# A change to a kernel

A Trainium2 kernel in raw Bass. Each change is traced through the code before it is run; then its result is given, and at the end why.

## The inputs

From the reference program:

~~~python
kernel_name = 'mk_conv_preact_d4_conv_nhwc256_r4_08f536'
~~~

The reference program's inputs, by name, type and shape:

~~~text
x: float32 [8, 16, 16, 64]
L0_conv_weight: float32 [144, 16, 16]
L0_conv_bias: float32 [16, 16]
L0_conv_gamma: float32 [16]
L0_conv_beta: float32 [16]
L0_conv_alpha: float32 [1]
L1_conv_Wq: float32 [64, 64]
L1_conv_Wk: float32 [64, 64]
L1_conv_Wv: float32 [64, 64]
L1_conv_w_lr: float32 [64]
L1_conv_w_forget: float32 [64]
L1_conv_w_eta: float32 [64]
L1_conv_w1_0: float32 [64, 128]
L1_conv_w2_0: float32 [128, 64]
L1_conv_w1_1: float32 [64, 128]
L1_conv_w2_1: float32 [128, 64]
L2_conv_W_qkv: float32 [192, 64]
L3_conv_in_w: float32 [64, 192]
L3_conv_in_b: float32 [192]
L3_conv_out_w: float32 [64, 64]
L3_conv_out_b: float32 [64]
L3_conv_gamma: float32 [64]
L3_conv_beta: float32 [64]
~~~

## The kernel

This version passes the check below. Parts that the changes do not touch are left out, as marked.

~~~python
from contextlib import ExitStack
import numpy as np
import concourse.bass as bass
from concourse import mybir
F32 = mybir.dt.float32
BF16 = mybir.dt.bfloat16
ALU = mybir.AluOpType
ACT = mybir.ActivationFunctionType
AX_X = mybir.AxisListType.X
B, H, W, C = 8, 16, 16, 64
BH, J = 2, 4
HW = H * W
POS = J * HW
NT = 2 * POS
P = 128
E1 = 128
NS = H
TOK = B * W
NK = 9
PADW = H + 6
NHD = 8
BANK = 512
GEPS = 1e-5
GC = 0.044715
GS = float(np.sqrt(2.0 / np.pi))
FILL = (1, 1, 1, 2)
POOL_SET = {"inv512": 1, "xpad": 2, "zero": 3, "bd": 10, "kv": 12, "scan": 16}
GRAD_SCALE = 2.0 / (W * C)
MAX_LR = 0.1
CONST_COLS = {}
# ... lines 31 to 37 stand in the diff
    return at
NCONST = _const_layout()
PARAM_COLS = {}
def _param_layout():
    at = 0
    for name, width in (("conv_bias", 2), ("conv_gamma", 2), ("conv_beta", 2), ("conv_alpha", 1), ("wk", P), ("wv", P),
# ... lines 44 to 50 left out
def conv_attn_scan_kernel(nc, xs_d, band_d, const_d, param_d, out_d):
    ctx = ExitStack()
    with ctx:
        def sb(name, shape):
            return ctx.enter_context(nc.sbuf_tensor(name, shape, F32))
        sems = {}
        def sem(name):
            if name not in sems:
                sems[name] = ctx.enter_context(nc.semaphore(name))
            return sems[name]
        ps = ctx.enter_context(nc.psum_tensor("ps", [P, 8, BANK], F32))
        psf = ps[:, :, :].rearrange("p b n -> p (b n)")
        const = sb("const_sb", [P, NCONST])
        param = sb("param_sb", [P, NPARAM])
        def cst(name, rows=P):
            a, b = CONST_COLS[name]
            return const[0:rows, a:b]
        def par(name):
            a, b = PARAM_COLS[name]
            return param[:, a:b]
        ident = cst("ident")
# ... lines 72 to 84 left out
        arena_att = sb("arena_att", [P, 2 * J * PADW * PADW + 2 * POS + NK * P + 2 * P])
        conv_cols, mem_cols, att_cols = carve(arena_conv), carve(arena_mem), carve(arena_att)
        xs = sb("xs_sb", [P, 2, BANK])
        sq = sb("sq", [P, 2, BANK])
# ... lines 89 to 100 left out
        xc = sb("xc", [P, POS])
        xn = sb("xn", [P, POS])
# ... lines 103 to 106 left out
        qraw = sb("qraw", [P, POS])
        nrm = sb("nrm", [P, POS])
        qt = sb("qt", [P, POS])
        kbd = sb("kbd", [P, NS * TOK])
# ... lines 111 to 142 left out
        k_inv = sb("k_inv", [P, 2 * J * BH])
        q_inv = sb("q_inv", [P, 2 * J * BH])
# ... lines 145 to 160 left out
        hf = sb("hf", [P, POS])
# ... lines 162 to 165 left out
        prod = att_cols(2, POS)
        mx = att_cols(P)
# ... lines 168 to 196 stand in the diff
            return buf_cols.rearrange("p (j g w) -> p j g w", j=J, g=BH)[64 * b2:64 * b2 + 64, :, b2, :]
        block = ctx.enter_context(nc.Block())
        @block.sync
        def _(sp):
# ... lines 201 to 204 left out
            for q in range(2):
                sp.wait_ge(sem("xo_ready"), q + 1)
                sp.dma_start(out_d[:, q, :, :], xo[:, q, :, :]).then_inc(sem("out_done"), 16)
            sp.wait_ge(sem("out_done"), 32)
        @block.gpsimd
        def _(pool):
            pool.memset(inv512[:, :], 1.0 / 512.0).then_inc(sem("pool_set"), 1)
            pool.memset(xpad[:, :, :, :], 0.0).then_inc(sem("pool_set"), 1)
            pool.memset(zero[:, :], 0.0).then_inc(sem("pool_set"), 1)
            pool.memset(kbd[:, :], 0.0).then_inc(sem("pool_set"), 1)
            pool.memset(vbd[:, :], 0.0).then_inc(sem("pool_set"), 1)
            pool.memset(h1bd[:, :], 0.0).then_inc(sem("pool_set"), 1)
            pool.memset(rbd[:, :], 0.0).then_inc(sem("pool_set"), 1)
            pool.memset(dhbd[:, :], 0.0).then_inc(sem("pool_set"), 1)
            pool.memset(r_fbd[:, :], 0.0).then_inc(sem("pool_set"), 1)
            pool.memset(u_tok[:, 1, :], 0.0).then_inc(sem("pool_set"), 1)
            pool.memset(kpad[:, :, :, :], 0.0).then_inc(sem("pool_set"), 1)
            pool.memset(vpad[:, :, :, :], 0.0).then_inc(sem("pool_set"), 1)
            pool.wait_ge(sem("q_inv"), 1)
# ... lines 224 to 227 left out
            with pool.Fori(0, NS) as t:
# ... lines 229 to 232 left out
                pool.tensor_tensor(spread_now[:, :], cst("block_j"), lrh[:, bass.ds(t, 1)].broadcast_to([P, J]),
                                   ALU.mult).then_inc(sem("keep_now"), 1)
# ... lines 235 to 239 left out
                def kept_part(m, new, done):
                    pool.wait_ge(sem(new), t + 1)
                    pool.tensor_tensor(qe[:, m, :].rearrange("p (b d) -> p b d", b=8),
                                       we[:, m, :].rearrange("p (b d) -> p b d", b=8),
                                       keep_now[:, 0:8].unsqueeze(2).broadcast_to([P, 8, C]),
                                       ALU.mult).then_inc(sem(done), 1)
# ... lines 246 to 252 left out
                pool.tensor_tensor(q10[:, :].rearrange("p (j e) -> p j e", j=J), w10[:, :].rearrange("p (j e) -> p j e", j=J),
                                   keep_now[:, 8:12].unsqueeze(2).broadcast_to([P, J, E1]),
                                   ALU.mult).then_inc(sem("q_10"), 1)
                pool.wait_ge(sem("h1_tok"), t + 1)
                pool.tensor_tensor(h1_fbd[:, :].rearrange("p (j n) -> p j n", j=J),
# ... lines 258 to 265 stand in the diff
            act.activation(sq[:, :, :], xs[:, :, :], ACT.Square).then_inc(sem("sq0"), 1)
            act.wait_ge(sem("const_in"), 16)
            act.wait_ge(sem("gvar0"), 1)
            act.activation(gst[:, 3, :], gst[:, 2, :], ACT.Sqrt, bias=cst("eps")).then_inc(sem("gstd0"), 1)
            act.wait_ge(sem("cvar"), 1)
            act.activation(csm[:, 2, :], csm[:, 1, :], ACT.Sqrt, bias=cst("eps")).then_inc(sem("cstd"), 1)
            act.wait_ge(sem("caff"), 1)
            for m in range(2):
                act.activation(relu_p[:, m, :], ps[:, m, :], ACT.Relu, bias=csm[:, 5, m:m + 1], scale=csm[:, 4, m:m + 1])
                act.activation(relu_n[:, m, :], ps[:, m, :], ACT.Relu, bias=csm[:, 7, m:m + 1],
                               scale=csm[:, 6, m:m + 1]).then_inc(sem("relu"), 1)
            act.wait_ge(sem("x1_tp"), 1)
            act.activation(xc[:, :], psf[:, 2 * BANK:4 * BANK], ACT.Copy).then_inc(sem("x1_ready"), 1)
            act.wait_ge(sem("nvar"), 1)
            act.activation(nsm[:, 2, :], nsm[:, 1, :], ACT.Sqrt, bias=cst("eps")).then_inc(sem("nstd"), 1)
# ... lines 281 to 297 stand in the diff
            for b2 in range(BH):
                act.activation(vbd[:, :].rearrange("p (t j g w) -> p g t j w", t=NS, j=J, g=BH)[64 * b2:64 * b2 + 64, b2],
                               psf[64 * b2:64 * b2 + 64, 4 * BANK:6 * BANK].rearrange("p (j t w) -> p t j w", j=J, t=NS),
                               ACT.Copy).then_inc(sem("v_ready"), 1)
            for half, bank in ((0, 6), (1, 4)):
                act.wait_ge(sem("ktok_tp"), half + 1)
                act.activation(ktok[:, half * POS:(half + 1) * POS], psf[:, bank * BANK:(bank + 2) * BANK], ACT.Copy)\
                   .then_inc(sem("ktok_ready"), 1)
            with act.Fori(0, NS) as t:
                def hidden(i, done, ready, kept):
                    act.wait_ge(sem(done), t + 1)
                    act.activation(act_u[:, i, :], ps[:, 4, P * i:P * i + P], ACT.Gelu_apprx_tanh).then_inc(sem(ready), 1)
                    act.activation(z_sq[:, i, :], ps[:, 4, P * i:P * i + P], ACT.Square)
                    act.activation(z_cp[:, i, :], ps[:, 4, P * i:P * i + P], ACT.Copy).then_inc(sem(kept), 1)
# ... lines 312 to 344 left out
            act.wait_ge(sem("nvar"), 2)
            act.activation(nsm[:, 2, :], nsm[:, 1, :], ACT.Sqrt, bias=cst("eps")).then_inc(sem("nstd"), 1)
            act.wait_ge(sem("aqkv_done"), 1)
            act.activation(aq[:, :], psf[:, 0:2 * BANK], ACT.Copy).then_inc(sem("aq_ready"), 1)
            act.wait_ge(sem("pool_set"), POOL_SET["kv"])
            act.wait_ge(sem("aqkv_done"), 3)
            act.activation(vpad[:, :, 3:3 + H, 3:3 + W], bhw(psf[:, 4 * BANK:6 * BANK], J), ACT.Copy).then_inc(sem("av_ready"), 1)
            act.wait_ge(sem("sub_ready"), 1)
            act.activation(att[:, :, :], att[:, :, :], ACT.Exp, scale=float((C // NHD) ** -0.5)).then_inc(sem("exp_done"), 1)
            act.wait_ge(sem("att_ready"), 1)
            for n in range(NK):
                if n >= 2:
                    act.wait_ge(sem("att_tp"), n - 1)
                act.activation(attx[n % 2][:, :].rearrange("p (h d) -> p h d", d=C // NHD),
                               att[:, n, :].unsqueeze(2).broadcast_to([P, P, C // NHD]), ACT.Copy).then_inc(sem("attx_ready"), 1)
# ... lines 360 to 391 stand in the diff
            def link(ins):
                linked[0] += 1
                ins.then_inc(sem("dve_link"), 1)
                dve.wait_ge(sem("dve_link"), linked[0])
# ... lines 396 to 404 left out
            dve.wait_ge(sem("pool_set"), POOL_SET["xpad"])
# ... lines 406 to 435 left out
            def group_norm(n):
# ... lines 437 to 439 left out
                for j in range(J):
                    last = dve.bn_aggr(nmv[:, j, :], nst[:, j, :])
# ... lines 442 to 448 left out
                dve.tensor_tensor(nsm[:, 1, :], nsm[:, 1, :], nsm[:, 3, :], ALU.subtract).then_inc(sem("nvar"), 1)
                dve.wait_ge(sem("nstd"), n + 1)
                link(dve.reciprocal(nsm[:, 5, :], nsm[:, 2, :]))
                for j in range(J):
                    dve.tensor_scalar(xn[:, j * HW:(j + 1) * HW], xc[:, j * HW:(j + 1) * HW], nsm[:, 0, j:j + 1],
                                      nsm[:, 5, j:j + 1], ALU.subtract, ALU.mult).then_inc(sem("xn_ready"), 1)
            dve.wait_ge(sem("x1_ready"), 1)
            group_norm(0)
            for m, new, buf in ((0, "w20_new", we), (1, "w11_new", we), (2, "q_21", qe)):
                dve.tensor_copy(buf[:, m, :].rearrange("p (b d) -> p b d", b=8),
                                par("mats_e")[:, m * C:(m + 1) * C].unsqueeze(1).broadcast_to([P, 8, C])).then_inc(sem(new), 1)
            dve.tensor_copy(w10[:, :].rearrange("p (j e) -> p j e", j=J), par("w1_0").unsqueeze(1).broadcast_to([P, J, E1]))\
               .then_inc(sem("w10_new"), 1)
            dve.wait_ge(sem("gate_sig"), 1)
# ... lines 463 to 469 stand in the diff
                            k_inv[:, :].unsqueeze(2).broadcast_to([P, 2 * J * BH, C])).then_inc(sem("k_spread"), 1)
            dve.wait_ge(sem("coef_ps"), 1)
            for i, buf in ((0, eta_e), (1, keep_e)):
                dve.tensor_copy(buf[:, :].rearrange("p (t j g) -> p g j t", t=NS, j=J),
                                ps[:, 7, 128 * i:128 * i + 128].rearrange("p (g j t) -> p g j t", g=BH, j=J))
            for i, buf in ((0, eta_d), (1, keep_d)):
                dve.tensor_copy(buf[:, :].rearrange("p (t j) -> p j t", t=NS),
                                ps[:, 7, 256 + 64 * i:320 + 64 * i].rearrange("p (j t) -> p j t", j=J))
            dve.tensor_copy(lrn[:, :], ps[:, 7, 384:384 + NS])
# ... lines 479 to 510 stand in the diff
                       .then_inc(sem(y), 1)
                def slope_1(i, t2):
                    dve.wait_ge(sem(t2), t + 1)
                    dve.scalar_tensor_tensor(z_s1[:, i, :], z_t2[:, i, :], -1.0, z_cp[:, i, :], ALU.add, ALU.mult).then_inc(sem("slope"), 1)
# ... lines 515 to 522 left out
                def by_pair(out, col, tp, done, scale):
                    dve.wait_ge(sem(tp), t + 1)
                    dve.scalar_tensor_tensor(out[:, :].rearrange("p (j n) -> p j n", j=J),
                                             ps[:, 7, col:col + P].unsqueeze(1).broadcast_to([P, J, P]), scale,
                                             cst("block_j").unsqueeze(2).broadcast_to([P, J, P]), ALU.mult, ALU.mult)\
                       .then_inc(sem(done), 1)
                def updated(m, grad, q, done):
                    dve.wait_ge(sem(grad), t + (1 if m < 3 else 2))
                    dve.wait_ge(sem(q), t + 1)
                    if m < 3:
# ... lines 533 to 539 stand in the diff
                    last = dve.tensor_tensor(halves(h1bd[:, :], b2), halves(ps[:, 5, 0:P], b2),
# ... lines 541 to 548 stand in the diff
                slope_3(0)
                dve.wait_ge(sem("h1mv"), t + 1)
                dve.wait_ge(sem("h2_ps"), t + 1)
                for b2 in range(BH):
                    last = dve.tensor_tensor(halves(rbd[:, :], b2), halves(ps[:, 5, P:2 * P], b2), halves(h1mv[:, :], b2), ALU.add)
                last.then_inc(sem("r_ready"), 1)
# ... lines 555 to 559 left out
                dve.scalar_tensor_tensor(dz[:, 1, :], z_g[:, 1, :], 1.0, ps[:, 4, 2 * P:3 * P], ALU.add, ALU.mult).then_inc(sem("dz1_ready"), 1)
                by_pair(r_fbd, 2 * P, "r_tp", "r_fbd", lrn[:, bass.ds(t, 1)])
                dve.wait_ge(sem("r_ready"), t + 1)
                dve.wait_ge(sem("dh1_ps"), t + 1)
                for b2 in range(BH):
# ... lines 565 to 571 stand in the diff
                updated(1, "g11", "q_11", "w11_new")
                updated(3, "g10", "q_10", "w10_new")
# ... lines 574 to 576 left out
            dve.tensor_tensor(we[:, 2, :], ps[:, 2, :], qe[:, 2, :], ALU.add).then_inc(sem("w21_new"), 1)
# ... lines 578 to 582 left out
            dve.tensor_scalar(wme[:, :, :], wms[:, :, :], 1.0 / B, None, ALU.mult).then_inc(sem("wm_sum"), 1)
            dve.wait_ge(sem("hf_done"), 1)
            link(dve.tensor_tensor(hf[:, :], psf[:, 4 * BANK:6 * BANK], qt[:, :], ALU.add))
            dve.tensor_tensor(xh[:, :], xc[:, :], hf[:, :], ALU.add).then_inc(sem("hf_ready"), 1)
            dve.wait_ge(sem("hf_ready"), 1)
# ... lines 588 to 598 stand in the diff
            for n in range(NK):
                if n >= 2:
                    dve.wait_ge(sem("score_done"), n - 1)
                dve.tensor_tensor(bhw(prod[:, n % 2, :], J), bhw(aq[:, :], J), shifted(kpad, n), ALU.mult).then_inc(sem("qk_ready"), 1)
            dve.wait_ge(sem("score_done"), NK)
            s_all = psf[:, 0:NK * P]
            link(dve.tensor_reduce(mx[:, :], s_all.rearrange("p (k n) -> p n k", k=NK), AX_X, ALU.max))
            dve.tensor_tensor(att[:, :, :], s_all.rearrange("p (k n) -> p k n", k=NK),
                              mx[:, :].unsqueeze(1).broadcast_to([P, NK, P]), ALU.subtract).then_inc(sem("sub_ready"), 1)
# ... lines 608 to 613 left out
            for n in range(NK):
                dve.wait_ge(sem("att_tp"), n + 1)
                if n >= 2:
                    dve.wait_ge(sem("av_done"), n - 1)
                a0 = (2 if n % 2 else 0) * BANK
                dve.tensor_tensor(bhw(prod[:, n % 2, :], J), bhw(psf[:, a0:a0 + 2 * BANK], J), shifted(vpad, n), ALU.mult)\
                   .then_inc(sem("pv_ready"), 1)
# ... lines 621 to 653 stand in the diff
            pe.wait_ge(sem("x_in"), 16)
# ... lines 655 to 657 left out
            for q in range(2):
                mm = pe.matmul(ps[:, 1, :], inv512[:, :], sq[:, q, :], start=(q == 0), stop=(q == 1))
            mm.then_inc(sem("gsum0"), 1)
            pe.wait_ge(sem("band_in"), 16)
            pe.wait_ge(sem("const_in"), 16)
            for m in range(2):
                for q in range(2):
                    pe.wait_ge(sem("xpad_ready"), q + 1)
                    for d in range(3):
                        mm = pe.matmul(ps[:, m, :], bandv[:, q, d, m, :], xpad[:, q, :, d:d + C],
# ... lines 668 to 674 left out
            for j in range(J):
                for q in range(2):
                    col = 2 * BANK + j * HW + q * P
                    mm = pe.transpose(psf[:, col:col + P], xs[:, q, j * P:(j + 1) * P], ident)
            mm.then_inc(sem("x1_tp"), 1)
            def keep_warm(bank, n):
                for _ in range(n):
                    pe.matmul(ps[:, bank, :], zero_bf[:, 0:P], zero_bf[:, :], start=True, stop=True)
            pe.wait_ge(sem("pool_set"), POOL_SET["zero"])
# ... lines 684 to 691 left out
            pe.wait_ge(sem("xn_ready"), J)
            def project(bank, w, src):
                for n in range(2):
                    mm = pe.matmul(ps[:, bank + n, :], w, src[:, n * BANK:(n + 1) * BANK], start=True, stop=True)
                return mm
# ... lines 697 to 704 stand in the diff
                                   cst("ones64")[:, 0:P:64], start=True, stop=True)
                return mm
            def turn_all(at, src):
# ... lines 708 to 715 stand in the diff
                    r = 3 * b2 + gate
                    pe.matmul(ps[:, 7, 128 * i + 64 * b2:128 * i + 64 * b2 + 64], const[0:6, r:r + 1].broadcast_to([6, P]),
                              vals[:, :], start=True, stop=True)
                pe.matmul(ps[:, 7, 256 + 64 * i:320 + 64 * i], cst("half_sel", 6)[:, i * P:(i + 1) * P], vals[:, :], start=True, stop=True)
            for j in range(J):
                mm = pe.matmul(ps[:, 7, 384:384 + NS], cst("tok_sel", 6)[:, j * P:(j + 1) * P], vals[:, j * NS:(j + 1) * NS],
                               start=(j == 0), stop=(j == J - 1))
# ... lines 723 to 732 stand in the diff
                for t in range(NS // 2):
                    mm = pe.transpose(psf[:, bank * BANK + t * P:bank * BANK + (t + 1) * P],
# ... lines 735 to 746 stand in the diff
                if m == 2:
# ... lines 748 to 751 left out
            pe.wait_ge(sem("pool_set"), POOL_SET["bd"])
            with pe.Fori(0, NS) as t:
                def per_pair(bank, col, w, x):
                    for j in range(J):
                        mm = pe.matmul(ps[:, bank, col + 32 * j:col + 32 * j + 32], w[:, P * j:P * j + P],
# ... lines 757 to 760 left out
                def turn_weights(bank, m):
                    for j in range(J):
                        mm = turn(bank, P * j, we[:, m, P * j:P * j + P])
                    return mm
                def gradient(m, left, right, half):
                    cols = slice(half * BANK // 2, (half + 1) * BANK // 2)
                    return pe.matmul(ps[:, m, cols], left, right[:, cols], start=False, stop=False, skip_group_check=True)
                pe.wait_ge(sem("w10_new"), t + 1)
                for j in range(J):
                    mm = pe.matmul(ps[:, 4, 32 * j:32 * j + 32], w10[:, P * j:P * j + P], kbd[:, bass.ds(t * P + 32 * j, 32)],
# ... lines 771 to 801 left out
                keep_warm(5, FILL[3])
                pe.wait_ge(sem("dz1_ready"), t + 1)
# ... lines 804 to 830 stand in the diff
            pe.matmul(ps[:, 2, BANK // 2:], u_tok[:, 1, :], r_fbd[:, BANK // 2:], start=False, stop=False,
                      skip_group_check=True).then_inc(sem("g21"), 1)
            pe.wait_ge(sem("wm_sum"), 1)
            pe.matmul(ps[:, 4, 0:E1], cst("dup64"), w10s[:, :], start=True, stop=True)
            pe.transpose(ps[:, 4, E1:2 * E1], w11s[:, :, :].rearrange("p g d -> p (g d)"), ident).then_inc(sem("wm_tp"), 1)
            pe.wait_ge(sem("wm_ready"), 1)
            def up(w, src, i):
                for n in range(4):
                    bh, half = n // 2, n % 2
# ... lines 840 to 843 left out
            def down(w, bank, i):
                for n in range(4):
                    bh, half = n // 2, n % 2
                    pe.wait_ge(sem("uf_ready"), 4 * i + n + 1)
                    mm = pe.matmul(ps[64 * bh:64 * bh + 64, bank + half, :], w, uf[:, n * BANK:(n + 1) * BANK], start=True, stop=True)
# ... lines 849 to 855 left out
            pe.wait_ge(sem("xn_ready"), 2 * J)
# ... lines 857 to 859 left out
            pe.wait_ge(sem("aq_ready"), 1)
            pe.wait_ge(sem("ak_ready"), 1)
            for n in range(NK):
                pe.wait_ge(sem("qk_ready"), n + 1)
                for i in range(8):
                    col = P * n + 16 * i
                    mm = pe.matmul(psf[:, col:col + 16], prod[:, n % 2, i * P:(i + 1) * P], cst("head_sel"), start=True, stop=True)
                mm.then_inc(sem("score_done"), 1)
            def turn_att(n):
# ... lines 869 to 872 left out
                for i in range(8):
                    mm = pe.transpose(psf[:, a0 + i * P:a0 + (i + 1) * P], attx[n % 2][:, i * P:(i + 1) * P], ident)
                mm.then_inc(sem("att_tp"), 1)
# ... lines 876 to 878 left out
            for n in range(NK):
                if n + 1 < NK:
                    turn_att(n + 1)
                pe.wait_ge(sem("pv_ready"), n + 1)
                for i in range(2):
# ... lines 884 to 916 stand in the diff
        a, b = CONST_COLS[name]
        v = np.asarray(value, np.float32).reshape(-1, b - a)
        c[:v.shape[0], a:b] = v
    i = np.arange(P)
    put("ident", np.eye(P))
    put("pair_half", 0.5 * (i[:, None] // 2 == i[None] // 2))
    put("sum16", (i[:, None] // 16 == i[None] // 16) / 16.0)
    put("ones64", i[:, None] // 64 == i[None] // 64)
# ... lines 925 to 931 stand in the diff
    for b2 in range(BH):
        half[3 * b2 + 2, 0, b2] = 1
        half[3 * b2 + 1, 1, b2] = 1
# ... lines 935 to 947 left out
def kernel(x, L0_conv_weight, L0_conv_bias, L0_conv_gamma, L0_conv_beta, L0_conv_alpha, L1_conv_Wq, L1_conv_Wk, L1_conv_Wv,
# ... lines 949 to 960 left out
    def put(name, value):
        a, b = PARAM_COLS[name]
        blk[:, a:b] = np.asarray(value).reshape(P, b - a)
    def rows16(v):
        return np.repeat(np.asarray(v).reshape(2, 8), 16, axis=1).T
# ... lines 966 to 997 left out
~~~

## The check

Each version is built for the chip and then run in the instruction-level simulator with its race detector on. The run must end, and the outputs must be finite and agree with the reference within bounds. A version can fail by a data race, a semaphore race, a deadlock, NaN or inf, wrong values, a read of memory that it has not written, or a refusal by the build. The simulator fills memory that was never written with NaN and refuses most reads of bytes that still belong to an earlier tile.

## Change 1, to the kernel above

~~~diff
--- before.py
+++ after.py
@@ -31,7 +31,7 @@
 def _const_layout():
     at = 0
     for name, width in (("ident", P), ("pair_half", P), ("sum16", P), ("ones64", P), ("dup64", P), ("head_sel", BH * NHD),
-                        ("center_d", C), ("block_j", J), ("half_sel", 2 * P), ("tok_sel", J * P), ("gate_scale", 2),
+                        ("center_neg", C), ("center_neg_t", P), ("block_j", J), ("half_sel", 2 * P), ("tok_sel", J * P), ("gate_scale", 2),
                         ("eps", 1)):
         CONST_COLS[name] = (at, at + width)
         at += width
@@ -168,29 +168,35 @@
         att = att_cols(NK, P)
         rs = att_cols(P)
         attx = (qraw, qt)
-        SW, SH = B * W, H * W
+        ROW = W * (H + 1)
         mem_again, att_again, conv_again = carve(arena_mem), carve(arena_att), carve(arena_conv)
-        in_w = sb("in_w", [P, SW * (H + 1)])
-        lam_w = mem_again(SW * (H + 1))
-        lam_h = mem_again(SH * (B + 1))
-        in_h = mem_again(SH * (B + 1))
-        fw = att_again(SW * (H + 1))
-        rw = att_again(SW * (H + 1))
-        fh = att_again(SH * (B + 1))
-        rh = conv_again(SH * (B + 1))
-        oml = kbd
+        lam = mem_again(B * ROW)
+        inp = mem_again(B * ROW)
+        sw = mem_again(B * ROW)
+        rw = att_again(B * ROW)
+        lam_b = att_again(HW * (B + 1))
+        inp_b = att_again(HW * (B + 1))
+        fb = conv_again(HW * (B + 1))
+        rb = sb("rb", [P, HW * (B + 1)])
+        tot = conv_again(NT)
+        xrow = mem_again(2, J, P)
         sig_i = vbd
         silu = ktok
         og = uf
-        nbias = sb("nbias", [P, 1])
-        tot = conv_again(NT)
-        yc = qraw
+        wout = sb("wout", [P, C])
+        cm = sb("cm", [P, 2 * C])
+        bout = sb("bout", [P, C])
         ysq = qt
+        yv = sb("yv", [P, 2 * B])
         xo = xh[:, :].rearrange("p (q j n) -> p q j n", q=2, j=J)
+        NWC = 4
         def seq_w(buf, lo, hi):
-            return buf[:, :].rearrange("p (b w s) -> p b s w", b=B, w=W)[:, lo:hi, 1:H + 1, :]
-        def seq_h(buf, lo, hi):
-            return buf[:, :].rearrange("p (h w s) -> p s h w", h=H, w=W)[:, 1 + lo:1 + hi, :, :]
+            return buf[:, :].rearrange("p (b w s) -> p b s w", w=W, s=H + 1)[:, lo:hi, 1:H + 1, :]
+        def seq_b(buf, n):
+            return buf[:, :].rearrange("p (w h s) -> p s h w", w=W, h=H)[:, 1 + 2 * n:3 + 2 * n]
+        def seqs_b(buf, wc):
+            n = W // NWC * H * (B + 1)
+            return buf[:, wc * n:(wc + 1) * n]
         def bhw(ap, n=B):
             return ap.rearrange("p (b h w) -> p b h w", b=n, h=H)
         def halves(buf_cols, b2):
@@ -258,8 +264,14 @@
                                    h1_tok[:, :].unsqueeze(1).broadcast_to([P, J, P]),
                                    spread_now[:, :].unsqueeze(2).broadcast_to([P, J, P]), ALU.mult).then_inc(sem("h1_fbd"), 1)
             pool.wait_ge(sem("hf_done"), 2)
-            for buf, n in ((lam_w, H), (in_w, H), (lam_h, B), (in_h, B)):
+            for buf, n in ((lam, H), (inp, H), (lam_b, B), (inp_b, B)):
+                if buf is lam_b:
+                    pool.wait_ge(sem("av_done"), NK)
                 pool.memset(buf[:, :].rearrange("p (n s) -> p n s", s=n + 1)[:, :, 0], 0.0).then_inc(sem("pool_set"), 1)
+            for n in range(4):
+                cols = slice(2 * n * ROW, 2 * (n + 1) * ROW)
+                pool.wait_ge(sem("scan_w"), n + 1)
+                pool.tensor_tensor(sw[:, cols], sw[:, cols], rw[:, cols], ALU.add).then_inc(sem("sw_ready"), 1)
         @block.scalar
         def _(act):
             act.wait_ge(sem("x_in"), 16)
@@ -281,17 +293,17 @@
             act.preload_act_table_set("gelu_apprx_tanh_and_others")
             act.wait_ge(sem("gate_done"), 1)
             act.activation(gates[:, :], psf[0:6, 0:POS], ACT.Tanh, scale=0.5).then_inc(sem("gate_sig"), 1)
-            act.wait_ge(sem("k_done"), 1)
-            act.activation(sq[:, :, :], ps[:, 2:4, :], ACT.Square).then_inc(sem("k_sq"), 1)
+            act.wait_ge(sem("kq_done"), 1)
+            act.activation(sq[:, :, :], ps[:, 2:4, :], ACT.Square).then_inc(sem("kq_sq"), 1)
             act.preload_act_table_set("sqrt_and_others")
             act.activation(kraw[:, :], psf[:, 2 * BANK:4 * BANK], ACT.Copy).then_inc(sem("kraw"), 1)
-            act.wait_ge(sem("k_sum"), 1)
-            act.activation(k_inv[:, :], ps[:, 6, 0:2 * J * BH], ACT.Sqrt).then_inc(sem("k_norm"), 1)
-            act.wait_ge(sem("q_done"), 1)
-            act.activation(sq[:, :, :], ps[:, 4:6, :], ACT.Square).then_inc(sem("q_sq"), 1)
+            act.wait_ge(sem("kq_sum"), 1)
+            act.activation(k_inv[:, :], ps[:, 6, 0:2 * J * BH], ACT.Sqrt).then_inc(sem("kq_norm"), 1)
+            act.wait_ge(sem("kq_done"), 2)
+            act.activation(sq[:, :, :], ps[:, 4:6, :], ACT.Square).then_inc(sem("kq_sq"), 1)
             act.activation(qraw[:, :], psf[:, 4 * BANK:6 * BANK], ACT.Copy).then_inc(sem("qraw"), 1)
-            act.wait_ge(sem("q_sum"), 1)
-            act.activation(q_inv[:, :], ps[:, 6, 2 * J * BH:4 * J * BH], ACT.Sqrt).then_inc(sem("q_norm"), 1)
+            act.wait_ge(sem("kq_sum"), 2)
+            act.activation(q_inv[:, :], ps[:, 6, 2 * J * BH:4 * J * BH], ACT.Sqrt).then_inc(sem("kq_norm"), 1)
             act.preload_act_table_set("gelu_apprx_tanh_and_others")
             act.wait_ge(sem("pool_set"), POOL_SET["bd"] - 2)
             act.wait_ge(sem("v_done"), 1)
@@ -360,32 +372,28 @@
             act.wait_ge(sem("nvar"), 3)
             act.activation(nsm[:, 2, :], nsm[:, 1, :], ACT.Sqrt, bias=cst("eps")).then_inc(sem("nstd"), 1)
             act.wait_ge(sem("pool_set"), POOL_SET["scan"])
-            act.wait_ge(sem("nbias_set"), 1)
             for n in range(4):
-                act.wait_ge(sem("feat_done"), n + 1)
-                act.activation(seq_w(lam_w, 2 * n, 2 * n + 2), bhw(ps[:, n, :], 2), ACT.Sigmoid, bias=par("scan_b")[:, 0:1])
-                act.activation(oml[:, n * BANK:(n + 1) * BANK], ps[:, n, :], ACT.Sigmoid, bias=nbias[:, :], scale=-1.0)\
+                act.wait_ge(sem("feat_done"), 2 * n + 1)
+                act.activation(seq_w(lam, 2 * n, 2 * n + 2), bhw(ps[:, n, :], 2), ACT.Sigmoid, bias=par("scan_b")[:, 0:1])\
                    .then_inc(sem("lam_ready"), 1)
-            for n in range(4):
-                act.wait_ge(sem("feat_done"), 4 + n + 1)
+                act.activation(seq_b(lam_b, n), bhw(ps[:, n, :], 2), ACT.Sigmoid, bias=par("scan_b")[:, 0:1])\
+                   .then_inc(sem("lam_b"), 1)
+                act.wait_ge(sem("feat_done"), 2 * n + 2)
                 act.activation(sig_i[:, n * BANK:(n + 1) * BANK], ps[:, 4 + n, :], ACT.Sigmoid, bias=par("scan_b")[:, 1:2])\
                    .then_inc(sem("sig_ready"), 1)
             for n in range(4):
                 act.wait_ge(sem("feat_done"), 8 + n + 1)
                 act.activation(og[:, n * BANK:(n + 1) * BANK], ps[:, n, :], ACT.Sigmoid, bias=par("scan_b")[:, 2:3])\
                    .then_inc(sem("og_ready"), 1)
-            act.activation(seq_h(lam_h, 0, B), seq_w(lam_w, 0, B), ACT.Copy).then_inc(sem("lam_h"), 1)
-            act.wait_ge(sem("in_w"), 4)
-            act.activation(seq_h(in_h, 0, B), seq_w(in_w, 0, B), ACT.Copy).then_inc(sem("in_h"), 1)
-            act.wait_ge(sem("yc_done"), 1)
-            act.activation(yc[:, :], psf[:, 0:2 * BANK], ACT.Copy)
-            act.activation(ysq[:, :], psf[:, 0:2 * BANK], ACT.Square).then_inc(sem("ysq"), 1)
-            act.wait_ge(sem("yvar_done"), 1)
-            act.activation(nrm[:, :], psf[:, 2 * BANK:4 * BANK], ACT.Sqrt, scale=1.0 / C, bias=cst("eps")).then_inc(sem("ystd"), 1)
-            for q in range(2):
-                act.wait_ge(sem("xo_tp"), q + 1)
-                act.activation(xo[:, q, :, :], ps[:, 6 + q, :].rearrange("p (j n) -> p j n", j=J), ACT.Copy)\
-                   .then_inc(sem("xo_ready"), 1)
+                act.wait_ge(sem("inp_ready"), n + 1)
+                act.activation(seq_b(inp_b, n), seq_w(inp, 2 * n, 2 * n + 2), ACT.Copy).then_inc(sem("inp_b"), 1)
+            act.preload_act_table_set("sqrt_and_others")
+            for n in range(4):
+                act.wait_ge(sem("out_mm"), n + 1)
+                act.activation(ysq[:, n * 4 * C:(n + 1) * 4 * C].rearrange("p (i c) -> p i c", c=C),
+                               ps[:, n, :].rearrange("p (i c) -> p i c", c=2 * C)[:, :, 0:C], ACT.Square).then_inc(sem("ysq"), 1)
+            act.wait_ge(sem("yvar"), 4)
+            act.activation(yv[:, :], yv[:, :], ACT.Sqrt, scale=1.0 / C, bias=cst("eps")).then_inc(sem("ystd"), 1)
         @block.vector
         def _(dve):
             linked = [0]
@@ -463,7 +471,7 @@
             link(dve.tensor_reduce(gsum[:, :], gates[:, :].rearrange("p (n w) -> p n w", w=W), AX_X, ALU.add))
             dve.tensor_scalar(vals[:, :], gsum[:, :], cst("gate_scale", 6)[:, 0:1], cst("gate_scale", 6)[:, 1:2], ALU.mult, ALU.add)\
                .then_inc(sem("vals"), 1)
-            dve.wait_ge(sem("k_norm"), 1)
+            dve.wait_ge(sem("kq_norm"), 1)
             link(dve.tensor_scalar(k_inv[:, :], k_inv[:, :], 1e-12, None, ALU.max))
             link(dve.reciprocal(k_inv[:, :], k_inv[:, :]))
             dve.tensor_copy(nrm[:, :].rearrange("p (n c) -> p n c", c=C),
@@ -479,32 +487,32 @@
             dve.tensor_scalar(lrh[:, :], ps[:, 7, 384:384 + NS], 0.5, None, ALU.mult).then_inc(sem("coef_ready"), 1)
             dve.wait_ge(sem("pool_set"), POOL_SET["bd"] - 2)
             dve.wait_ge(sem("kraw"), 1)
-            dve.wait_ge(sem("k_inv_tp"), 1)
+            dve.wait_ge(sem("inv_tp"), 1)
             for b2 in range(BH):
                 s = slice(64 * b2, 64 * b2 + 64)
                 last = dve.tensor_tensor(kbd[:, :].rearrange("p (t j g w) -> p g t j w", t=NS, j=J, g=BH)[s, b2],
                                          kraw[s, :].rearrange("p (j t w) -> p t j w", j=J, t=NS),
                                          psf[s, 0:2 * BANK].rearrange("p (j t w) -> p t j w", j=J, t=NS), ALU.mult)
             last.then_inc(sem("kbd_ready"), 1)
-            dve.wait_ge(sem("q_norm"), 1)
+            dve.wait_ge(sem("kq_norm"), 2)
             link(dve.tensor_scalar(q_inv[:, :], q_inv[:, :], 1e-12, None, ALU.max))
             dve.reciprocal(q_inv[:, :], q_inv[:, :]).then_inc(sem("q_inv"), 1)
             dve.wait_ge(sem("qraw"), 1)
-            dve.wait_ge(sem("q_inv_tp"), 1)
+            dve.wait_ge(sem("inv_tp"), 2)
             dve.tensor_tensor(qt[:, :], qraw[:, :], psf[:, 2 * BANK:4 * BANK], ALU.mult).then_inc(sem("qt_ready"), 1)
             dve.wait_ge(sem("m_zero"), 3)
             dve.wait_ge(sem("g10"), 1)
             dve.wait_ge(sem("coef_ready"), 1)
             with dve.Fori(0, NS) as t:
-                def mom_scale(m, done):
+                def mom_scale(m):
                     if m < 3:
                         v = ps[:, m, :].rearrange("p (b d) -> p b d", b=8)
                         dve.tensor_tensor(v, v, eta_e[:, bass.ts(t, 8)].unsqueeze(2).broadcast_to([P, 8, C]), ALU.mult)\
-                           .then_inc(sem(done), 1)
+                           .then_inc(sem("scaled"), 1)
                     else:
                         v = ps[:, 3, :].rearrange("p (j e) -> p j e", j=J)
                         dve.tensor_tensor(v, v, eta_d[:, bass.ts(t, J)].unsqueeze(2).broadcast_to([P, J, E1]), ALU.mult)\
-                           .then_inc(sem(done), 1)
+                           .then_inc(sem("scaled"), 1)
                 def arg(i, kept, y):
                     dve.wait_ge(sem(kept), t + 1)
                     dve.scalar_tensor_tensor(z_y[:, i, :], z_sq[:, i, :], 1.0 / GC, z_cp[:, i, :], ALU.add, ALU.mult)\
@@ -533,7 +541,7 @@
                         dve.tensor_tensor(we[:, m, :], ps[:, m, :], qe[:, m, :], ALU.add).then_inc(sem(done), 1)
                     else:
                         dve.tensor_tensor(w10[:, :], ps[:, 3, :], q10[:, :], ALU.add).then_inc(sem(done), 1)
-                mom_scale(1, "m11_scaled")
+                mom_scale(1)
                 updated(2, "g21", "q_21", "w21_new")
                 dve.wait_ge(sem("h1_ps"), t + 1)
                 for b2 in range(BH):
@@ -541,8 +549,8 @@
                                              halves(kbd[:, bass.ts(t, P)], b2), ALU.add)
                 last.then_inc(sem("h1_ready"), 1)
                 arg(0, "z0_kept", "y0")
-                mom_scale(0, "m20_scaled")
-                mom_scale(2, "m21_scaled")
+                mom_scale(0)
+                mom_scale(2)
                 slope_1(0, "t2_0")
                 arg(1, "z1_kept", "y1")
                 slope_2(0)
@@ -565,7 +573,7 @@
                     last = dve.scalar_tensor_tensor(halves(dhbd[:, :], b2), halves(ps[:, 5, 2 * P:3 * P], b2), 0.5,
                                                     halves(rbd[:, :], b2), ALU.mult, ALU.add)
                 last.then_inc(sem("dh1_ready"), 1)
-                mom_scale(3, "m10_scaled")
+                mom_scale(3)
                 dve.wait_ge(sem("du0_done"), t + 1)
                 dve.scalar_tensor_tensor(dz[:, 0, :], z_g[:, 0, :], 1.0, ps[:, 4, 3 * P:4 * P], ALU.add, ALU.mult).then_inc(sem("dz0_ready"), 1)
                 by_pair(dh_fbd, 3 * P, "dh1_tp", "dh_fbd", lrn[:, bass.ds(t, 1)])
@@ -588,11 +596,19 @@
             dve.wait_ge(sem("hf_done"), 2)
             link(dve.tensor_tensor(xc[:, :], psf[:, 6 * BANK:8 * BANK], xh[:, :], ALU.add))
             group_norm(1)
+            dve.tensor_scalar(wout[0:C, :], par("out_w")[0:C, 0:C], par("ln_gamma")[0:C], None, ALU.mult).then_inc(sem("wout"), 1)
             dve.wait_ge(sem("pool_set"), POOL_SET["kv"] - 1)
             dve.wait_ge(sem("aqkv_done"), 2)
             dve.tensor_copy(kpad[:, :, 3:3 + H, 3:3 + W], bhw(psf[:, 2 * BANK:4 * BANK], J)).then_inc(sem("ak_ready"), 1)
             dve.wait_ge(sem("ak_ready"), 1)
             dve.wait_ge(sem("aq_ready"), 1)
+            def gate_chunk(wc):
+                n = W // NWC
+                dve.wait_ge(sem("og_ready"), 4)
+                dve.wait_ge(sem("sum_done"), wc + 1)
+                dve.tensor_tensor(bhw(tot)[:, :, :, wc * n:(wc + 1) * n],
+                                  ps[:, 4 + wc, :].rearrange("p (b w h) -> p b h w", b=B, w=n),
+                                  bhw(og[:, :])[:, :, :, wc * n:(wc + 1) * n], ALU.mult).then_inc(sem("tot_ready"), 1)
             def shifted(buf, n):
                 dy, dx = 3 * (n // 3), 3 * (n % 3)
                 return buf[:, :, dy:dy + H, dx:dx + W]
@@ -621,33 +637,51 @@
             dve.wait_ge(sem("av_done"), NK)
             link(dve.tensor_tensor(xc[:, :], psf[:, 4 * BANK:6 * BANK], xc[:, :], ALU.add))
             group_norm(2)
-            dve.tensor_scalar(nbias[:, :], par("scan_b")[:, 0:1], -1.0, None, ALU.mult).then_inc(sem("nbias_set"), 1)
+            dve.wait_ge(sem("xrow_tp"), 1)
+            dve.tensor_copy(cm[:, 0:C], cst("center_neg"))
+            dve.tensor_copy(cm[:, C:2 * C], ps[:, 6, 0:C])
+            link(dve.tensor_copy(bout[:, :], ps[:, 6, C:2 * C]))
+            dve.tensor_tensor(xrow[:, :, :, :].rearrange("p q j (g c) -> p (q j g) c", c=C),
+                              psf[:, 4 * BANK:6 * BANK].rearrange("p (n c) -> p n c", c=C),
+                              bout[:, :].unsqueeze(1).broadcast_to([P, 16, C]), ALU.add).then_inc(sem("xrow_ready"), 1)
             for n in range(4):
                 cols = slice(n * BANK, (n + 1) * BANK)
+                rows = slice(2 * n * ROW, 2 * (n + 1) * ROW)
                 dve.wait_ge(sem("lam_ready"), n + 1)
                 dve.wait_ge(sem("sig_ready"), n + 1)
-                link(dve.scalar_tensor_tensor(silu[:, cols], ps[:, 4 + n, :], par("scan_b")[:, 1:2], sig_i[:, cols], ALU.add, ALU.mult))
-                dve.tensor_tensor(seq_w(in_w, 2 * n, 2 * n + 2), bhw(silu[:, cols], 2), bhw(oml[:, cols], 2), ALU.mult)\
-                   .then_inc(sem("in_w"), 1)
-            dve.wait_ge(sem("in_w"), 4)
-            dve.tensor_tensor_scan(fw[:, :], lam_w[:, :], in_w[:, :], 0.0, ALU.mult, ALU.add)
-            link(dve.tensor_tensor_scan(rw[:, ::-1], lam_w[:, ::-1], in_w[:, ::-1], 0.0, ALU.mult, ALU.add))
-            link(dve.tensor_tensor(fw[:, :], fw[:, :], rw[:, :], ALU.add))
-            dve.wait_ge(sem("lam_h"), 1)
-            dve.wait_ge(sem("in_h"), 1)
-            dve.tensor_tensor_scan(fh[:, :], lam_h[:, :], in_h[:, :], 0.0, ALU.mult, ALU.add)
-            link(dve.tensor_tensor_scan(rh[:, ::-1], lam_h[:, ::-1], in_h[:, ::-1], 0.0, ALU.mult, ALU.add))
-            link(dve.tensor_tensor(fh[:, :], fh[:, :], rh[:, :], ALU.add))
-            link(dve.tensor_tensor(bhw(tot[:, :]), seq_w(fw, 0, B), seq_h(fh, 0, B), ALU.add))
-            dve.wait_ge(sem("og_ready"), 4)
-            dve.tensor_tensor(tot[:, :], tot[:, :], og[:, :], ALU.mult).then_inc(sem("tot_ready"), 1)
+                dve.scalar_tensor_tensor(silu[:, cols], ps[:, 4 + n, :], par("scan_b")[:, 1:2], sig_i[:, cols], ALU.add, ALU.mult)\
+                   .then_inc(sem("silu"), 1)
+                dve.wait_ge(sem("silu"), n + 1)
+                for b in (2 * n, 2 * n + 1):
+                    last = dve.scalar_tensor_tensor(seq_w(inp, b, b + 1)[:, 0], seq_w(lam, b, b + 1)[:, 0], -1.0,
+                                                    bhw(silu)[:, b], ALU.add, ALU.mult)
+                last.then_inc(sem("inp_ready"), 1)
+                dve.wait_ge(sem("inp_ready"), n + 1)
+                dve.tensor_tensor_scan(sw[:, rows], lam[:, rows], inp[:, rows], 0.0, ALU.mult, ALU.add)
+                dve.tensor_tensor_scan(rw[:, rows][:, ::-1], lam[:, rows][:, ::-1], inp[:, rows][:, ::-1], 0.0, ALU.mult, ALU.add)\
+                   .then_inc(sem("scan_w"), 1)
+            dve.wait_ge(sem("lam_b"), 4)
+            dve.wait_ge(sem("inp_b"), 4)
+            for wc in range(NWC):
+                f, r, la, x = (seqs_b(buf, wc) for buf in (fb, rb, lam_b, inp_b))
+                dve.tensor_tensor_scan(f, la, x, 0.0, ALU.mult, ALU.add).then_inc(sem("scan_b"), 1)
+                dve.tensor_tensor_scan(r[:, ::-1], la[:, ::-1], x[:, ::-1], 0.0, ALU.mult, ALU.add).then_inc(sem("scan_b"), 1)
+                if wc:
+                    gate_chunk(wc - 1)
+            gate_chunk(NWC - 1)
+            for n in range(4):
+                dve.wait_ge(sem("ysq"), n + 1)
+                dve.tensor_reduce(yv[:, 4 * n:4 * n + 4], ysq[:, n * 4 * C:(n + 1) * 4 * C].rearrange("p (i c) -> p i c", c=C), AX_X,
+                                  ALU.add).then_inc(sem("yvar"), 1)
             dve.wait_ge(sem("ystd"), 1)
-            link(dve.reciprocal(nrm[:, :], nrm[:, :]))
-            link(dve.tensor_tensor(yc[:, :], yc[:, :], nrm[:, :], ALU.mult))
-            dve.tensor_scalar(yc[:, :], yc[:, :], par("ln_gamma"), par("ln_beta"), ALU.mult, ALU.add).then_inc(sem("yn_ready"), 1)
-            dve.wait_ge(sem("proj_done"), 1)
-            dve.scalar_tensor_tensor(xc[:, :], psf[:, 4 * BANK:6 * BANK], par("out_b"), xc[:, :], ALU.add, ALU.add)\
-               .then_inc(sem("x4_ready"), 1)
+            link(dve.reciprocal(yv[:, :], yv[:, :]))
+            for q in range(2):
+                for b in range(B):
+                    col = (2 * b + q) * 2 * C + C
+                    g, j = b // J, b % J
+                    last = dve.scalar_tensor_tensor(xo[:, q, j, g * C:(g + 1) * C], psf[:, col:col + C], yv[:, 2 * b + q:2 * b + q + 1],
+                                                    xrow[:, q, j, g * C:(g + 1) * C], ALU.mult, ALU.add)
+                last.then_inc(sem("xo_ready"), 1)
         @block.tensor
         def _(pe):
             pe.wait_ge(sem("pool_set"), POOL_SET["inv512"])
@@ -697,8 +731,8 @@
             for n in range(2):
                 mm = pe.matmul(ps[0:6, n, :], par("gates"), xn[:, n * BANK:(n + 1) * BANK], start=True, stop=True)
             mm.then_inc(sem("gate_done"), 1)
-            project(2, par("wk"), xn).then_inc(sem("k_done"), 1)
-            project(4, par("wq"), xn).then_inc(sem("q_done"), 1)
+            project(2, par("wk"), xn).then_inc(sem("kq_done"), 1)
+            project(4, par("wq"), xn).then_inc(sem("kq_done"), 1)
             def square_sums(col):
                 for i in range(2 * J):
                     mm = pe.matmul(ps[:, 6, col + BH * i:col + BH * i + BH], sq[:, i // J, (i % J) * P:(i % J + 1) * P],
@@ -708,8 +742,8 @@
                 for i in range(2 * J):
                     mm = pe.transpose(psf[:, at * BANK + i * P:at * BANK + (i + 1) * P], src[:, i * P:(i + 1) * P], ident)
                 return mm
-            pe.wait_ge(sem("k_sq"), 1)
-            square_sums(0).then_inc(sem("k_sum"), 1)
+            pe.wait_ge(sem("kq_sq"), 1)
+            square_sums(0).then_inc(sem("kq_sum"), 1)
             pe.wait_ge(sem("vals"), 1)
             for i, gate in ((0, 2), (1, 1)):
                 for b2 in range(BH):
@@ -723,10 +757,10 @@
             mm.then_inc(sem("coef_ps"), 1)
             pe.wait_ge(sem("gate_sig"), 1)
             pe.wait_ge(sem("k_spread"), 1)
-            turn_all(0, nrm).then_inc(sem("k_inv_tp"), 1)
-            pe.wait_ge(sem("q_sq"), 1)
-            pe.wait_ge(sem("k_norm"), 1)
-            square_sums(2 * J * BH).then_inc(sem("q_sum"), 1)
+            turn_all(0, nrm).then_inc(sem("inv_tp"), 1)
+            pe.wait_ge(sem("kq_sq"), 2)
+            pe.wait_ge(sem("kq_norm"), 1)
+            square_sums(2 * J * BH).then_inc(sem("kq_sum"), 1)
             pe.wait_ge(sem("qraw"), 1)
             project(4, par("wv"), xn).then_inc(sem("v_done"), 1)
             def turn_keys(bank, half):
@@ -735,12 +769,12 @@
                                       kbd[:, half * POS + t * P:half * POS + (t + 1) * P], ident)
                 mm.then_inc(sem("ktok_tp"), 1)
             pe.wait_ge(sem("kbd_ready"), 1)
-            pe.wait_ge(sem("q_norm"), 1)
+            pe.wait_ge(sem("kq_norm"), 2)
             pe.wait_ge(sem("coef_ready"), 1)
             turn_keys(6, 0)
             pe.wait_ge(sem("kraw"), 1)
             pe.wait_ge(sem("q_spread"), 1)
-            turn_all(2, hf).then_inc(sem("q_inv_tp"), 1)
+            turn_all(2, hf).then_inc(sem("inv_tp"), 1)
             pe.wait_ge(sem("v_ready"), 2)
             turn_keys(4, 1)
             for m in range(4):
@@ -804,27 +838,27 @@
                 per_pair(5, 2 * P, we[:, 1, :], dz[:, 1, :]).then_inc(sem("dh1_ps"), 1)
                 pe.wait_ge(sem("w20_d"), t + 1)
                 turn(6, 2 * P, dz[:, 1, :]).then_inc(sem("dz1_tp"), 1)
-                pe.wait_ge(sem("m21_scaled"), t + 1)
+                pe.wait_ge(sem("scaled"), 4 * t + 3)
                 pe.wait_ge(sem("r_fbd"), t + 1)
                 gradient(2, u_tok[:, 1, :], r_fbd, 0)
                 pe.wait_ge(sem("dh1_ready"), t + 1)
                 per_pair(4, 3 * P, wd[:, 0, :], dhbd).then_inc(sem("du0_done"), 1)
                 turn(7, 3 * P, dhbd[:, :]).then_inc(sem("dh1_tp"), 1)
                 pe.wait_ge(sem("dz1_tok"), t + 1)
-                pe.wait_ge(sem("m11_scaled"), t + 1)
+                pe.wait_ge(sem("scaled"), 4 * t + 1)
                 pe.wait_ge(sem("h1_fbd"), t + 1)
                 gradient(1, dz_tok[:, 1, :], h1_fbd, 0)
                 pe.wait_ge(sem("dz0_ready"), t + 1)
                 turn(6, 3 * P, dz[:, 0, :]).then_inc(sem("dz0_tp"), 1)
                 gradient(1, dz_tok[:, 1, :], h1_fbd, 1).then_inc(sem("g11"), 1)
-                pe.wait_ge(sem("m10_scaled"), t + 1)
+                pe.wait_ge(sem("scaled"), 4 * t + 4)
                 pe.wait_ge(sem("k_fbd"), t + 1)
                 pe.wait_ge(sem("dz0_tok"), t + 1)
                 for j in range(J):
                     mm = pe.matmul(ps[:, 3, P * j:P * j + P], k_fbd[:, P * j:P * j + P], dz_tok[:, 0, :], start=False, stop=False,
                                    skip_group_check=True)
                 mm.then_inc(sem("g10"), 1)
-                pe.wait_ge(sem("m20_scaled"), t + 1)
+                pe.wait_ge(sem("scaled"), 4 * t + 2)
                 pe.wait_ge(sem("dh_fbd"), t + 1)
                 gradient(0, u_tok[:, 0, :], dh_fbd, 0)
                 gradient(0, u_tok[:, 0, :], dh_fbd, 1).then_inc(sem("g20"), 1)
@@ -884,33 +918,47 @@
                     mm = pe.matmul(ps[:, 4 + i, :], ident, prod[:, n % 2, i * BANK:(i + 1) * BANK], start=(n == 0), stop=(n == NK - 1))
                 mm.then_inc(sem("av_done"), 1)
             norm_group(2)
-            pe.wait_ge(sem("xn_ready"), 3 * J)
-            for f in range(3):
-                for n in range(4):
-                    bh, half = n // 2, n % 2
-                    bank = (4 if f == 1 else 0) + n
-                    if f == 1 and n == 3:
-                        pe.wait_ge(sem("nvar"), 3)
-                    if f == 2:
-                        pe.wait_ge(sem("lam_ready"), n + 1)
-                    pe.matmul(ps[:, bank, :], par("scan_w")[64 * bh:64 * bh + 64, f * P:(f + 1) * P],
-                              xn[64 * bh:64 * bh + 64, half * BANK:(half + 1) * BANK], start=True, stop=True).then_inc(sem("feat_done"), 1)
-            pe.wait_ge(sem("tot_ready"), 1)
-            for n in range(4):
-                bh, half = n // 2, n % 2
-                mm = pe.matmul(ps[64 * bh:64 * bh + 64, half, :], cst("center_d"), tot[:, n * BANK:(n + 1) * BANK], start=True, stop=True)
-            mm.then_inc(sem("yc_done"), 1)
-            pe.wait_ge(sem("ysq"), 1)
-            for n in range(2):
-                mm = pe.matmul(ps[:, 2 + n, :], cst("ones64"), ysq[:, n * BANK:(n + 1) * BANK], start=True, stop=True)
-            mm.then_inc(sem("yvar_done"), 1)
-            pe.wait_ge(sem("yn_ready"), 1)
-            project(4, par("out_w"), yc).then_inc(sem("proj_done"), 1)
-            pe.wait_ge(sem("x4_ready"), 1)
             for q in range(2):
                 for j in range(J):
-                    mm = pe.transpose(ps[:, 6 + q, j * P:(j + 1) * P], xc[:, j * HW + q * P:j * HW + (q + 1) * P], ident)
-                mm.then_inc(sem("xo_tp"), 1)
+                    col = 4 * BANK + (q * J + j) * P
+                    pe.transpose(psf[:, col:col + P], xc[:, j * HW + q * P:j * HW + (q + 1) * P], ident)
+            pe.wait_ge(sem("wout"), 1)
+            pe.matmul(ps[:, 6, 0:C], cst("center_neg_t", C), wout[0:C, :], start=True, stop=True)
+            pe.matmul(ps[:, 6, C:2 * C], par("ln_beta")[0:C].broadcast_to([C, P]), par("out_w")[0:C, 0:C], start=True, stop=False)
+            pe.matmul(ps[:, 6, C:2 * C], par("out_b")[0:C].broadcast_to([C, P]), cst("ident", C)[:, 0:C], start=False, stop=True)\
+              .then_inc(sem("xrow_tp"), 1)
+            keep_warm(0, 7)
+            pe.wait_ge(sem("xn_ready"), 3 * J)
+            def feature(f, n, bank):
+                bh, half = n // 2, n % 2
+                pe.matmul(ps[:, bank, :], par("scan_w")[64 * bh:64 * bh + 64, f * P:(f + 1) * P],
+                          xn[64 * bh:64 * bh + 64, half * BANK:(half + 1) * BANK], start=True, stop=True).then_inc(sem("feat_done"), 1)
+            for n in range(4):
+                feature(0, n, n)
+                if n == 0:
+                    pe.wait_ge(sem("xrow_ready"), 1)
+                feature(1, n, 4 + n)
+            for n in range(4):
+                pe.wait_ge(sem("lam_b"), n + 1)
+                feature(2, n, n)
+            pe.wait_ge(sem("sw_ready"), 4)
+            pe.wait_ge(sem("silu"), 4)
+            for wc in range(NWC):
+                n = W // NWC
+                pe.matmul(ps[:, 4 + wc, :], ident,
+                          sw[:, :].rearrange("p (b w s) -> p b w s", b=B, w=W)[:, :, wc * n:(wc + 1) * n, 1:], start=True, stop=False)
+            for wc in range(NWC):
+                for i, buf in enumerate((fb, rb)):
+                    pe.wait_ge(sem("scan_b"), 2 * wc + i + 1)
+                    mm = pe.matmul(ps[:, 4 + wc, :], ident, seqs_b(buf, wc).rearrange("p (n s) -> p s n", s=B + 1)[:, 1:, :],
+                                   start=False, stop=(i == 1))
+                mm.then_inc(sem("sum_done"), 1)
+            pe.wait_ge(sem("og_ready"), 4)
+            pe.wait_ge(sem("tot_ready"), NWC)
+            for n in range(4):
+                for i in range(4 * n, 4 * n + 4):
+                    mm = pe.matmul(psf[:, i * P:(i + 1) * P], tot[:, i * P:(i + 1) * P], cm[:, :], start=True, stop=True)
+                mm.then_inc(sem("out_mm"), 1)
 def _constants():
     c = np.zeros((P, NCONST), np.float32)
     def put(name, value):
@@ -925,7 +973,9 @@
     put("dup64", i[:, None] % 64 == i[None] % 64)
     put("head_sel", i[:, None] // 8 == np.arange(BH * NHD)[None])
     ch = 2 * (i // 4) + i % 2
-    put("center_d", (ch[:, None] == np.arange(C)[None]) - 1.0 / C)
+    center_neg = 1.0 / C - (ch[:, None] == np.arange(C)[None])
+    put("center_neg", center_neg)
+    put("center_neg_t", center_neg.T)
     put("block_j", i[:, None] // 32 == np.arange(J)[None])
     half = np.zeros((6, 2, BH, 64), np.float32)
     tok = np.zeros((6, J, J, BH, W), np.float32)
~~~

### Trace

1. The diff, in order.
- Constants: `center_d` becomes `center_neg` (64 columns) and `center_neg_t` (128).
- Buffers: `lam`, `inp`, `sw`, `xrow` carved from arena_mem; `rw`, `lam_b`, `inp_b` from arena_att; `fb`, `tot` from arena_conv; new `rb`, `wout`, `cm`, `bout`, `yv`; `in_w` and `nbias` removed.
- Pool: four pad memsets, then `sw += rw` in four pieces.
- ACT, PE and DVE: K and Q semaphores merged into `kq_*` and `inv_tp`; four `m*_scaled` merged into `scaled`.
- Tail: features, scans, gating, layer norm and projection rewritten; banks 0-7.

2. Merged K/Q counters. `kq_done` is raised only by PE (K, then Q), `kq_sq` and `kq_norm` only by ACT, `kq_sum` and `inv_tp` only by PE. Waits of 1 select the K event and 2 the Q event. Could the second increment come first? Each counter has one issuing engine, ACT is FIFO and matmuls complete in program order by the Trainium skill's PSUM page. The second `sq` write still follows `kq_sum` 1, so PE has read the K squares. Closed.

3. `scaled`. DVE calls `mom_scale` in the order 1, 0, 2, 3, so trip t gives 4t+1 for m=1, 4t+2 for m=0, 4t+3 for m=2, 4t+4 for m=3. PE waits 4t+3 before `gradient(2`, 4t+1 before `gradient(1`, 4t+4 before bank 3, 4t+2 before `gradient(0`. At t=0: 3, 1, 4, 2; at t=7: 31, 29, 32, 30; at t=15: 63, 61, 64, 62. All match.

4. Space. ROW = 16·17 = 272, B·ROW = 2176, HW·9 = 2304. arena_att holds 3872+2048+1152+256 = 7328; the new use is 2176+2304+2304 = 6784, which fits. arena_conv takes 2304+2048, as before. arena_mem now takes 3·2176+1024 = 7552 against 6784 earlier; its size line is left out. Separate SBUF grows about 2 KiB per partition net; the total cannot be formed.

5. Are reused arena bytes free? Pool clears the `lam` and `inp` pads after `hf_done` 2. Before clearing `lam_b`, `pool.wait_ge(sem("av_done"), NK)` covers `prod`, whose last reader is the `av_done` matmul. ACT waits `pool_set` 16 = 12+4 before writing either. DVE writes `rw` after its own `av_done` NK wait. `ysq = qt` was an `attx` buffer; its PE transposes precede `out_mm` on the same queue. Closed for the printed users.

6. Preparation of the output weights. PE transposes `xc` into banks 4 and 5 after `norm_group(2)`; DVE's earlier read of those banks is linked ahead of `group_norm(2)`. The waits inside `norm_group` are not printed. Bank 6 gets `center_neg @ wout` in columns 0:64 (lhsT [64,128], rhs [64,64]), then a group in 64:128. That group's start clears the bank's bits, but the first group is complete and only bits are cleared. The second matmul adds the out_b row to beta·W. DVE waits `xrow_tp`, reads banks 4-6 and raises `xrow_ready`, while `keep_warm` is on bank 0. Bank 0's last attention read by DVE is n=8, covered by `pv_ready` 9.

7. Features. PE order is f0 n0, f1 n0, f0 n1 and so on, so `feat_done` is 1, 2, 3, ..., 8. ACT waits 2n+1 and 2n+2: 1/2 at n=0, 5/6 at n=2, 7/8 at n=3. The first bank 4 write follows `xrow_ready`. The removed `nvar` 3 wait guarded bank 7; does anything replace it? `xn_ready` 3·J follows `nvar` on DVE, so it does. The third feature overwrites bank n only after `lam_b` n+1, the later of ACT's two reads.

8. Scan values. `(lam-1)*silu` is the negative input, and `center_neg` is negated, so y has the right sign. Column s=0 is zero in both factors and resets either direction. `sw` and `rw` pieces are 544 columns; `scan_w` is on the second scan and DVE is FIFO, so Pool's add sees both. ACT copies `inp` to `inp_b` after `inp_ready`, and DVE scans after `lam_b` 4 and `inp_b` 4. `tensor_tensor_scan` inputs include pads whose Pool writes are ordered through ACT's `pool_set` wait.

9. Sums. Chunk wc of `lam_b` is 4·16·9 = 576 columns, layout (w h s). The view `p s n`[1:] gives 8 batches × 64 (w h); the `sw` view gives 8×4×16, also (b w h). Both total 512, one bank. PE waits `silu` 4 before overwriting banks 4-7, which covers both the DVE and ACT readers, since DVE waited `sig_ready`. `scan_b` waits are 1,2 at wc=0 through 7,8 at wc=3. `gate_chunk(wc)` reads bank 4+wc after `sum_done` wc+1 while PE is on a later bank. Could gating deadlock? `gate_chunk(0)` comes after scan pair 1 and needs only pair 0, so no.

10. Gate operands: `tot` view, `ps` as `p b h w` and `og` are each 8×16×4, three free dims, one PSUM input. The `inp` write is split per batch to two free dims. `bhw(silu)` and `bhw(tot)` are passed without a slice; how `ktok` is declared is not printed.

11. Output. `out_mm` n fills bank n with i = 4n..4n+3, 128 columns each, after `og_ready` 4 frees banks 0-3. ACT squares columns 0:64 of each; DVE reduces into `yv[4n:4n+4]`; ACT takes the root with 1/C and eps after `yvar` 4. DVE reads column (2b+q)·128+64: b=0,q=0 gives 64, b=7,q=1 gives 1984. Batch b is g=b//4, j=b%4, the layout of the transposed `xc` rows. gamma is folded into `wout`, beta and out_b into `xrow`. `xo_ready` reaches 1 then 2, as SP expects. DVE's bank reads follow `ystd`, after ACT's last PSUM read.

12. No printed line fails. The riskiest new access is PE's overwrite of banks 4-7 with the direction sums, closed by `pe.wait_ge(sem("silu"), 4)`. The remaining risk is the unseen size of arena_mem and the total SBUF space. The forecast is that the version passes.

Verdict before the run: it passes the check (chance of passing: 79 in 100).

### Result

The version passed the check.

## Why change 1 passed

A near version failed with a data race:

~~~text
RaceCondition: Single-core race (core 0)
WRITE(arena_att) without proper synchronization with prior op WRITE(arena_att) which is Pool instruction #196, but this WRITE is only synchronized with Pool instructions through #193.
Prior Instruction I-138 :  PL Memset out=[dt.float32@arena_att_set+2176:[[7328, 128], [9, 256]]] mode=Const constant=0  update:S[pool_set]++1
Current Instruction I-603 : DVE TensorTensor wait:S[aq_ready]>=1 out=[dt.float32@arena_att_set+3872:[[7328, 128], [1, 1024]]] in=[dt.float32@kraw_set:[[1024, 128], [1, 1024]], dt.float32@arena_att_set:[[7328, 128], [484, 4], [22, 16], [1, 16]]] op=AluOpType.mult  update:S[qk_ready]++1
~~~

From that version to this one:

~~~diff
--- before.py
+++ after.py
@@ -266,4 +266,6 @@
             pool.wait_ge(sem("hf_done"), 2)
             for buf, n in ((lam, H), (inp, H), (lam_b, B), (inp_b, B)):
+                if buf is lam_b:
+                    pool.wait_ge(sem("av_done"), NK)
                 pool.memset(buf[:, :].rearrange("p (n s) -> p n s", s=n + 1)[:, :, 0], 0.0).then_inc(sem("pool_set"), 1)
             for n in range(4):
~~~

The riskiest spot is the new home of `lam_b` and `inp_b`. Before the change, Pool's pad memsets touched only `arena_mem` and the separate `in_w`, so `pool.wait_ge(sem("hf_done"), 2)` was enough. Now `lam_b` occupies columns 2176-4479 of `arena_att` and `inp_b` columns 4480-6783. There `vpad` (1936-3871), `prod` (3872-5919), `mx` and `att` are still in use by attention after `hf_done` 2.

The near version lacked the two lines before the memset. Its message names that memset, I-138 (`arena_att` from 2176, step 9, 256 elements, last column 4471). Against it stands I-603, the DVE multiply with `qk_ready` that writes `prod` at 3872. DVE was ordered with Pool only through #193, while the memset is #196. A zero could therefore fall into live attention data.

`pool.wait_ge(sem("av_done"), NK)` closes this. PE's ninth `av_done` follows `pv_ready` 9, so DVE has read `vpad` and written the last `prod`, and PE has read it. `pv_ready` 9 follows `att_tp` 9, PE's transposes of the last `attx`; ACT's last read of `att` is then done too, provided PE waits for `attx_ready` in the left-out lines of `turn_att`. ACT then waits `pool_set` 16 before filling the buffers. The rule, from the message: two writes of the same bytes by different engines need an order that a wait creates.

On a chip. No chip run of this version is shown, and a pass in the simulator leaves that open.

The trace in hindsight. The forecast was right. Step 5 decided it: it quoted the `av_done` wait and tied it to the reuse of `arena_att`. It argued from `prod` alone; `vpad`, `mx` and `att` lie under the new buffers as well, and the same wait covers `vpad` and `mx` by the printed chain, and `att` through PE's wait for `attx`, which is not printed. Step 12 ranked the overwrite of banks 4-7 as riskiest, but the near run shows the arena reuse was the place that broke. The pass settles the doubts left by unprinted lines: the size of `arena_mem` and the SBUF total (step 4), the waits inside `norm_group` (step 6) and the form of `ktok` (step 10). Step 5's `hf_done` guard for `arena_mem` also rested on left-out users.

To carry over. When a change moves a buffer that one engine clears early into an arena whose earlier tenants are still live, work out the overlapping columns and check that the clear waits for the last access of every tenant, not only for the event that freed its old place.
